# A change to a kernel

A Trainium2 kernel in Tile. Each change is traced through the code before it is run; then its result is given, and at the end why.

## The inputs

The reference program's inputs, by name, type and shape:

~~~text
x: float32 [2, 512, 64, 32]
L0_conv_Wq: float32 [576, 512]
L0_conv_Wk: float32 [576, 512]
L0_conv_Wv: float32 [512, 512]
L0_conv_Wout: float32 [512, 512]
L0_conv_bout: float32 [512]
L1_attn_Wqkv: float32 [512, 1536]
L1_attn_Wout: float32 [512, 512]
L1_attn_bout: float32 [512]
L1_attn_conv_w: float32 [8, 1, 33, 1]
L1_ffn_qidx: int32 [512, 512]
L1_ffn_scales: float32 [4096]
L1_ffn_W: float32 [512, 512]
~~~

## The kernel

This version passes the check below. Parts that the changes do not touch are left out, as marked.

~~~python
from contextlib import ExitStack
import numpy as np
import concourse.bass as bass
import concourse.tile as tile
from concourse import bass_isa, mybir
from concourse._compat import with_exitstack
from concourse.masks import make_identity
F32 = mybir.dt.float32
I32 = mybir.dt.int32
AF = mybir.ActivationFunctionType
ALU = mybir.AluOpType
AX = mybir.AxisListType
P = 128
B, C, H, W = 2, 512, 64, 32
S = H * W
KC = C // P
HEADS, D = 8, 64
NPAIR = HEADS // 2
TB = 512
NTB = S // TB
# ... lines 21 to 23 left out
KER, HALO = 33, 16
# ... lines 25 to 49 left out
):
    nc = tc.nc
    dram = ctx.enter_context(tc.tile_pool(name="dram", bufs=1, space=bass.MemoryType.DRAM))
    const = ctx.enter_context(tc.tile_pool(name="const", bufs=1))
    small = ctx.enter_context(tc.tile_pool(name="small", bufs=4))
# ... lines 55 to 134 left out
        pp = sc_bank(f"pp_{name}")
# ... lines 136 to 174 left out
    with ExitStack() as a_ctx:
        w0 = a_ctx.enter_context(tc.tile_pool(name="w0", bufs=1))
        xpool = a_ctx.enter_context(tc.tile_pool(name="xb0", bufs=5))
        qopool = a_ctx.enter_context(tc.tile_pool(name="qo0", bufs=NPAIR))
# ... lines 179 to 202 left out
        for b in range(B):
# ... lines 204 to 208 left out
                qo = qopool.tile([P, S], F32, tag="qo", name=f"qo0_{b}_{hp}")
# ... lines 210 to 241 left out
            for t in range(NTB):
                toks = slice(t * TB, (t + 1) * TB)
# ... lines 244 to 258 left out
    band = keep.tile([P, HEADS, BANDW], F32, name="band")
# ... lines 260 to 266 left out
    with ExitStack() as b_ctx:
        with tc.tile_pool(name="bandrow", bufs=1) as brow:
# ... lines 269 to 313 left out
        for hp in range(NPAIR):
# ... lines 315 to 428 left out
    qopool = ctx.enter_context(tc.tile_pool(name="qo1", bufs=NPAIR))
    for b in range(B):
# ... lines 431 to 436 left out
        with ExitStack() as c_ctx:
            w1 = c_ctx.enter_context(tc.tile_pool(name=f"w1_{b}", bufs=2))
            kvpool = c_ctx.enter_context(tc.tile_pool(name=f"kv1_{b}", bufs=1))
            ppool = c_ctx.enter_context(tc.tile_pool(name=f"p1_{b}", bufs=2))
            for hp in range(NPAIR):
                w = load_qkv(w1, hp, 3, f"c_{b}_{hp}")
                qo = qopool.tile([P, S], F32, tag="qo", name=f"qo1_{b}_{hp}")
# ... lines 444 to 453 left out
                def second3(i, p):
                    h, t = divmod(i, 2)
                    values_of(ppool, p, S, lambda c: v[:, c, h, :], y[:, h, t, :], f"3_{b}_{hp}_{i}")
                pending = None
                for i in range(4):
                    h, t = divmod(i, 2)
                    rows_h = slice(h * D, (h + 1) * D)
                    p = weights_of(
                        ppool, qL[b][hp][rows_h, t * P : (t + 1) * P], kT[rows_h, :], S, f"3_{b}_{hp}_{i}"
                    )
                    if pending is not None:
# ... lines 465 to 480 left out
                def first1(i):
                    p = ppool.tile([P, 2, 2, LM], F32, tag="p", name=f"p1_{b}_{hp}_{i}")
                    nm = small.tile([P, 2, 2], F32, tag="nm4", name=f"nm1_{b}_{hp}_{i}")
                    for h in range(2):
                        rows_h = slice(h * D, (h + 1) * D)
                        sc = sc_bank(f"sc1_{b}_{hp}_{i}_{h}").rearrange("p (t n) -> p t n", n=LM)
                        for t in range(2):
                            st = 2 * i + t
                            nc.tensor.matmul(
                                sc[:, t, :], lhsT=qo[rows_h, st * P : (st + 1) * P],
# ... lines 491 to 498 left out
                def second1(i, p):
# ... lines 500 to 506 left out
                    for t in range(2):
                        st = 2 * i + t
                        name = f"1_{b}_{hp}_{st}"
                        acc = ms_bank(f"acc_{name}")
                        av = acc[:, : 2 * (D + 1)].rearrange("p (h d) -> p h d", h=2)
                        conv = acc[:, 256 : 256 + P]
# ... lines 513 to 537 left out
                        into_columns(o, qo[:, st * P : (st + 1) * P], name)
                pending = None
                for i in range(NST // 2):
                    p = first1(i)
                    if pending is not None:
# ... lines 543 to 545 left out
        with ExitStack() as d_ctx:
            w2 = d_ctx.enter_context(tc.tile_pool(name=f"w2_{b}", bufs=1))
            xpool = d_ctx.enter_context(tc.tile_pool(name=f"xb1_{b}", bufs=3))
            lnpool = d_ctx.enter_context(tc.tile_pool(name=f"ln1_{b}", bufs=2))
            wo1_sb = w2.tile([P, NPAIR, C], F32, name=f"wo1_sb{b}")
            nc.sync.dma_start(wo1_sb, chunked(wo1))
            for t in range(NTB):
                toks = slice(t * TB, (t + 1) * TB)
                xb = xpool.tile([P, KC, TB], F32, tag="xb", name=f"x1_{b}_{t}")
                nc.sync.dma_start(xb, chunked(x1_d[b])[:, :, toks])
# ... lines 556 to 563 left out
                        )
                    nc.vector.tensor_tensor(xb[:, m, :], fp, xb[:, m, :], ALU.add)
                nc.gpsimd.dma_start(chunked(out[b])[:, :, toks], xb)
SAFE = 60.0
GROUP = 2
Q = P // 4
CUBE = 0.25 ** (1.0 / 3.0)
BAND = P + 2 * HALO
ORDER = "1omnonmmnomomnnm2mnoonmnmnmoomnnm3mnoonmnmmnoomnnmnmmmnmnmmmnmmmmnmnmmmm"
# ... lines 573 to 579 stand in the diff
PREFETCH = 36
TABLE = (
    (1, 2, 3, 4, 6, 7), (1, 2, 3, 4, 5, 6, 7, 10, 11, 18, 19, 20), (1, 2, 3, 4, 5, 6, 7, 10, 11, 22, 23, 24),
    (18, 19, 20, 21, 22, 23, 24, 26, 27, 28), (), (15, 16, 17, 18, 19, 22, 23, 24), (1, 2, 3, 4, 5, 6, 7, 8, 10, 11, 12, 13, 14, 15, 16, 18, 19, 20, 21, 22, 23, 24), (),
)
WAIT = 4
EARLY = KC - 1
NVS = 3, 3, 3, 1
FEW = (2, 1), (1, 2), (1, 1), (2, 2)
# ... lines 589 to 613 left out
):
    nc = tc.nc
    dram = ctx.enter_context(tc.tile_pool(name="dram1", bufs=1, space=bass.MemoryType.DRAM))
    const = ctx.enter_context(tc.tile_pool(name="const1", bufs=1))
    small = ctx.enter_context(tc.tile_pool(name="small1", bufs=2))
    banks = ExitStack()
    ps = banks.enter_context(tc.tile_pool(name="ps1", bufs=2, space=bass.MemoryType.PSUM))
    qopool = ctx.enter_context(tc.tile_pool(name="qo1", bufs=NPAIR + 1))
    apool = ctx.enter_context(tc.tile_pool(name="a1", bufs=2))
    lpool = ctx.enter_context(tc.tile_pool(name="l1", bufs=1))
    both = ExitStack()
    xpool = both.enter_context(tc.tile_pool(name="x1", bufs=NTB))
# ... lines 626 to 628 left out
    wpool0 = only0.enter_context(tc.tile_pool(name="w0", bufs=1))
    x1_d = dram.tile([B, C, S], F32, name="x1_fd")
    xh_d = dram.tile([B, C, S], F32, name="xh_fd")
    mT_d = dram.tile([P, KC, C], F32, name="mT_fd")
    wl_d = dram.tile([P, EARLY, C], F32, name="wl_fd")
    k_d = dram.tile([B, NPAIR, P, S], F32, name="k_fd")
    v_d = dram.tile([B, NPAIR, P, S], F32, name="v_fd")
    X_d = dram.tile([B, NPAIR, 2, P, 2, LM], F32, name="X_fd")
    e_d = dram.tile([2, NPAIR, P, S], F32, name="e_fd")
    q_d = dram.tile([B, NPAIR, P, S], F32, name="q_fd")
    o_d = dram.tile([B, NPAIR, P, S], F32, name="o_fd")
# ... lines 640 to 645 left out
        return ps.tile([P, 512], F32, tag="pp", name=name)
# ... lines 647 to 661 left out
    def row_of(name):
        return apool.tile([P, TB], F32, tag="rinv", name=name, bufs=3)
# ... lines 664 to 675 left out
    def sums_of(rs, acc):
        for h in range(2):
            for j in range(2):
                lo = h * D + j * Q
                nc.tensor.matmul(
                    rs[lo : lo + Q, :LM], lhsT=ones[:, :Q], rhs=acc[:, h, j * LM : (j + 1) * LM],
                    start=True, stop=True,
                )
    def spread(dst, few):
        for h in range(2):
            for to in range(2):
                for j in range(2):
                    lo, src = h * D + to * Q, h * D + j * Q
                    nc.sync.dma_start(dst[lo : lo + Q, j * LM : (j + 1) * LM], few[src : src + Q, :])
    def advance(gens, n=1, whole=False):
        made, i = 0, 0
        while made < n and i < len(gens):
            got = next(gens[i], gens)
            if got is gens:
                gens.pop(i)
            elif got is GAP:
                i += 1
            elif got is REST:
# ... lines 699 to 704 left out
        for _ in gen:
            pass
    def gap(n=1):
        for _ in range(n):
# ... lines 709 to 715 left out
    def load_w0(kind, b, hp, queue=nc.sync):
        w, cols = {"q": wq0, "k": wk0, "v": wv0}[kind], slice(hp * P, (hp + 1) * P)
# ... lines 718 to 720 left out
    def load_we0(kind, hp, queue=nc.sync):
        w, cols = {"q": wq0, "k": wk0}[kind], slice(hp * P, (hp + 1) * P)
# ... lines 723 to 729 left out
    def load_x(src, b, name, first=0, n=NTB):
        tiles = []
# ... lines 732 to 747 left out
    def blocks_of(w1, w2):
        lo, hi = slice(0, 2), slice(2, 4)
        return {1: w1[:, lo, :], 2: w1[:, hi, :], 4: w2[:, hi, :]}
    def sums_of_blocks(w1, w2, few, s4):
        lo, hi = slice(0, 2), slice(2, 4)
# ... lines 753 to 758 left out
    class Tokens:
        def __init__(self, name, x0, x1):
            lo, hi = slice(0, 2), slice(2, 4)
            self.name, self.x0, self.x1 = name, x0, x1
            self.of = {1: x0[:, lo, :], 2: x0[:, hi, :], 3: x1[:, hi, :]}
        def begin(self):
            soon.extend(lambda m=m: self.sum(m) for m in (5, 6, 7, 4))
        def sum(self, m):
            if m in self.of:
                return
            lo, hi = slice(0, 2), slice(2, 4)
# ... lines 770 to 787 left out
    class Heads0:
        def __init__(self, b, hp):
            self.b, self.hp = b, hp
            self.name = f"f0_{b}_{hp}"
            self.plain = (b, hp) in ((0, 0), (1, 1))
            self.couple = (b, hp) in ((0, 1), (1, 2))
            self.coupled = (b, hp) in ((0, 2), (1, 3))
            self.order = (1, 0) if (b, hp) in ((0, 2), (1, 2)) else (0, 1)
            self.n_units = 13 if b else 15 if self.plain else 14
            if self.plain:
                kinds = "qk" if b == 0 else "kq"
                self.uses = [(kind, t) for kind in kinds for t in range(NTB)]
            else:
                self.uses = [(kind, 2 * tp + t) for tp in self.order for kind, t in (("k", 0), ("k", 1), ("q", 1), ("q", 0))]
            self.w, self.we, self.ws, self.e, self.ft = {}, {}, {}, {}, {}
            self.leads = (b, hp) in ((0, 1), (0, 2))
# ... lines 804 to 810 left out
        def load_v(self):
            if self.couple:
                w = qopool.tile([P, S], F32, tag="qo", name=f"wv_{self.name}")
                w = w.rearrange("p (j k n) -> p j k n", j=4, k=KC)
                for j in range(2):
                    cols = slice((self.hp + j) * P, (self.hp + j + 1) * P)
                    nc.sync.dma_start(w[:, j], chunked(wv0[:, cols]))
                w1, w2, few, s4 = (w[:, j] for j in range(4))
# ... lines 819 to 822 left out
        def begin(self):
            self.k = kvpool.tile([P, S], F32, tag="k", name=f"k_{self.name}")
            if self.coupled:
                return
            if self.couple:
                v = qopool.tile([P, S], F32, tag="qo", name=f"v_{self.next.name}")
                self.next.v = v.rearrange("p (c d) -> p c d", d=P)
            self.v = kvpool.tile([P, NST, P], F32, tag="v", name=f"v_{self.name}")
        def queries(self):
            self.q = qopool.tile([P, S], F32, tag="qo", name=f"q_{self.name}")
        def few(self, kinds, copy=nc.vector.tensor_copy):
# ... lines 834 to 870 left out
        def combine_w(self):
            wk, wq = self.w["k"], self.w["q"]
            lo, hi = slice(0, 2), slice(2, 4)
            few = wpool0.tile([P, KC, P], F32, tag="s", name=f"s_{self.name}")
            s4 = wpool0.tile([P, 2, P], F32, tag="s4", name=f"s4_{self.name}")
            self.ws = sums_of_blocks(wk, wq, few, s4)
        def combine_v(self):
            self.wvs = sums_of_blocks(*self.vs)
        def products(self, tp, part, after):
            name = f"{self.name}_{tp}"
            def product(to, m, start=True):
                need0(part, m)
                w, x = self.ws[m], part.of[m]
                for k in range(2):
                    nc.tensor.matmul(
                        to, lhsT=w[:, k, :], rhs=x[:, k, :],
                        start=start and k == 0, stop=k == 1, skip_group_check=True,
                    )
            def other(m):
                to = bank(f"pc{m}_{name}")
# ... lines 891 to 895 left out
            def begin(kind, t, bank):
                nc.vector.tensor_tensor(piece(kind, t), bank, self.e[kind, 2 * tp + t], ALU.add)
                if self.leads and tp != self.order[0]:
                    self.next.embed()
                else:
                    self.embed()
# ... lines 902 to 930 left out
        def values_of_two(self, tp, part, after):
            name = f"v_{self.name}_{tp}"
            def product(to, m, start=True):
# ... lines 934 to 936 left out
                for j in range(TB // P):
                    cols = slice(j * P, (j + 1) * P)
# ... lines 939 to 952 left out
            def begin(i, t, bank):
                nc.scalar.copy(piece(i, t), blocks(bank))
# ... lines 955 to 985 left out
        def units(self, xbs, parts, after=None, ready=None):
# ... lines 987 to 1066 left out
            def most(i, m):
# ... lines 1068 to 1093 left out
    def residual_units(b, t, xb, oTs, wo_sb, bias, name):
        toks = slice(t * TB, (t + 1) * TB)
# ... lines 1096 to 1109 left out
    def deviation(name):
        return apool.tile([P, TB], F32, tag="rstd", name=f"rstd_{name}", bufs=1)
    def statistics(xb, xn, part, name, squares, row, apart=False, back_to_exp=False):
# ... lines 1113 to 1126 left out
        for i, other in enumerate(others):
            to = sq[:, i * n : (i + 1) * n, :]
# ... lines 1129 to 1141 left out
    def norm0_steps(b, t, xb, xn, part, apart=False, halves=False):
        toks = slice(t * TB, (t + 1) * TB)
# ... lines 1144 to 1155 left out
    def finish0_units(b, oTs, others, outs_done):
# ... lines 1157 to 1163 left out
        def few(n):
# ... lines 1165 to 1188 left out
    def attention0(hd, filler, needed, n, before):
        steps = [(t, c) for t in range(NTB) for c in range(NST)]
        av, acc, first, late = None, None, None, None
# ... lines 1192 to 1207 left out
        def add(step, p):
            nonlocal acc, first
            t, c = step
            if c == 0:
                first = p
                acc = apool.tile([P, 2, TB], F32, tag="acc", name=f"acc_{hd.name}_{t}")
            else:
                nc.vector.tensor_tensor(acc, first if c == 1 else acc, p, ALU.add)
        def values(step, pp, its_acc):
# ... lines 1217 to 1220 left out
            for r in range(2):
                keys = slice(r * D, (r + 1) * D)
                for h in range(2):
                    half = slice(h * D, (h + 1) * D)
# ... lines 1225 to 1237 left out
        def inverse(t, acc):
            o, few = hd.q[:, t * TB : (t + 1) * TB], acc[:, 0, :LM]
# ... lines 1240 to 1249 left out
        for i in range(0, len(steps), GROUP):
# ... lines 1251 to 1258 left out
            pending = [(step, p, acc) for step, p in group]
# ... lines 1260 to 1267 left out
            if soon and not burst:
                soon.pop(0)()
            elif not burst and i // GROUP in table:
                advance(ffn_map)
        while needed in filler:
# ... lines 1273 to 1278 left out
    def table_rows(k, sc_sb, to, qi, qf, hits):
# ... lines 1280 to 1286 left out
        nc.vector.tensor_scalar(to, qf, 0.0, NF4[0], ALU.is_equal, ALU.mult)
        yield
        for i, level in enumerate(NF4):
            if i and level:
                hit = hits[i % len(hits)]
                nc.vector.tensor_scalar(hit, qf, float(i), level, ALU.is_equal, ALU.mult)
                nc.vector.tensor_tensor(to, to, hit, ALU.add)
            yield
        for j in range(C // 64):
            blk = to[:, j * 64 : (j + 1) * 64]
# ... lines 1297 to 1309 left out
    def feed_forward_map():
# ... lines 1311 to 1323 left out
        for m in range(KC):
# ... lines 1325 to 1329 left out
            row = row_of(f"mT_{m}")
# ... lines 1331 to 1337 left out
    def start_scale():
        m2 = small.tile([P, 2], F32, name="m2")
        for j, s in enumerate((rsum, csum)):
# ... lines 1341 to 1353 left out
    class Combined:
        def __init__(self, x0, x1, room):
            self.x0, self.x1, self.room = x0, x1, room
        def sums(self):
            lo, hi = slice(0, 2), slice(2, 4)
            x0, x1 = self.x0, self.x1
            t1, t2, t3, t4 = self.room(x1[:, lo, :])
            self.of = {1: x0[:, lo, :], 2: x0[:, hi, :], 3: x1[:, hi, :]}
            def call(m, out, a, b):
                def run():
                    nc.vector.tensor_tensor(out, a, b, ALU.subtract)
                    self.of[m] = out
                return run
            return [
                call(5, t1, x1[:, lo, :], x0[:, lo, :]),
                call(6, t2, x1[:, hi, :], t1),
                call(7, t3, x1[:, hi, :], x1[:, lo, :]),
# ... lines 1371 to 1376 stand in the diff
        def load_w(self, j, w=None):
            if w is None:
                w = wpool1.tile([P, KC, P], F32, tag="w", name=f"w{j}_{self.name}")
            lo = j * HEADS * D + self.hp * P
            nc.sync.dma_start(w, chunked(wqkv[:, lo : lo + P]))
# ... lines 1382 to 1388 stand in the diff
            lo, hi = slice(0, 2), slice(2, 4)
            self.ws = {1: wk[:, lo, :], 2: wk[:, hi, :], 4: wq[:, hi, :]}
            def room(name):
                return row_of(f"{name}_{self.name}").rearrange("p (k n) -> p k n", k=4)
            def call(m, out, a, b, op=ALU.subtract):
                def run():
                    to, *of = (f() if callable(f) else f for f in (out, a, b))
                    nc.vector.tensor_tensor(to, *of, op)
                    self.ws[m] = to
                return run
            def first():
                self.few = room("s")
                return self.few[:, lo, :]
            return [
                call(5, first, wq[:, lo, :], wq[:, hi, :], ALU.add),
                call(6, lambda: self.few[:, hi, :], lambda: self.ws[5], wk[:, lo, :]),
                call(7, wq[:, lo, :], wk[:, lo, :], wq[:, lo, :]),
                call(3, lambda: room("s4")[:, lo, :], wk[:, hi, :], lambda: self.ws[6]),
            ]
        def begin_landmarks(self, parts):
            self.marked = [False, False]
            self.big = small.tile([P, 2, parts], F32, tag="big", name=f"big_{self.name}", bufs=3)
            self.L = [
                lmpool.tile([P, LM], F32, tag=f"L{j}", name=f"L{j}_{self.name}") for j in range(2)
            ]
# ... lines 1414 to 1418 left out
        def stored(self, j, part, tokens, toks, scale=True):
            marks = slice(toks.start // POOL, toks.stop // POOL)
            nc.sync.dma_start((q_d, k_d)[j][self.b, self.hp][:, toks], tokens)
            def sums():
                nc.vector.tensor_reduce(
                    self.L[j][:, marks], tokens.rearrange("p (m l) -> p m l", l=POOL), AX.X, ALU.add
                )
            def most():
                nc.vector.tensor_reduce(
                    self.big[:, j, part : part + 1], tokens, AX.X, ALU.max, apply_absolute_value=True
                )
            scaled = [lambda: self.scaled(j)] if scale and toks.stop == S else []
            return [sums, *scaled, most]
        def bounds(self):
            most = small.tile([P, 4], F32, tag="most", name=f"most_{self.name}", bufs=3)
            nc.vector.tensor_reduce(most[:, :2], self.big, AX.X, ALU.max)
            for j in range(2):
                nc.vector.tensor_reduce(
                    most[:, 2 + j : 3 + j], self.L[j], AX.X, ALU.max, apply_absolute_value=True
                )
            c = B * NPAIR + 2 * self.i
            nc.vector.tensor_tensor(bound[:, c : c + 1], most[:, 2:3], most[:, 1:2], ALU.mult)
            nc.vector.scalar_tensor_tensor(
                bound[:, c + 1 : c + 2], most[:, :1], D**-0.5, most[:, 3:], ALU.mult, ALU.mult
            )
        def two(self, kind, name):
            name = f"{name}_{self.i}"
            if self.b == 0 and ITEMS[0][-1] != str(self.hp):
# ... lines 1447 to 1450 left out
        def attend(self):
# ... lines 1452 to 1469 left out
            def calls(h):
# ... lines 1471 to 1484 left out
            (n0, s0, r0), (n1, s1, r1) = calls(0), calls(1)
            return [n0, s0, n1, s1, r0, r1]
        def gram(self, h):
# ... lines 1488 to 1491 left out
            for t in range(2):
                pr = bank(f"pr_{i}_{h}_{t}")
                cols = slice(t * P, LM + 1)
                for k in range(2):
                    nc.tensor.matmul(
                        pr[:, cols],
                        lhsT=X[h][:, k, t * P : (t + 1) * P],
                        rhs=X[h][:, k, cols],
# ... lines 1500 to 1502 left out
                nc.scalar.copy(a[:, t, cols], pr[:, cols])
                nc.sync.dma_start(A_d[self.b, self.hp, h][:, t, t * P :], a[:, t, t * P : LM])
            nc.vector.tensor_copy(csum[:, i, 2 * h : 2 * h + 2], a[:, :, LM])
        def prefetch_k(self):
            self.k = kvpool.tile([P, S], F32, tag="v", name=f"k2_{self.name}")
            nc.sync.dma_start(self.k, k_d[self.b, self.hp])
            self.L = [lmpool.tile([P, LM], F32, tag="L0", name=f"L0_2_{self.name}")]
# ... lines 1510 to 1513 left out
            self.band = lmpool.tile([P, 2, BAND], F32, tag="band", name=f"band_{self.name}", bufs=1)
# ... lines 1515 to 1517 left out
        def attn3_begin(self):
            acc = zpool.tile([P, 2, 2, LM + 1], F32, tag="Q", name=f"acc3_{self.name}")
            acc = acc.rearrange("p h a b -> p (h a b)")[:, :1024]
# ... lines 1521 to 1543 left out
        def attn3_values(self, s):
            for j in range(2):
                c = 2 * s + j
                for h in range(2):
                    half = slice(h * D, (h + 1) * D)
# ... lines 1549 to 1564 left out
        def landmarks_values(self):
# ... lines 1566 to 1590 left out
            A = zpool.tile([P, 2, 2, LM + 1], F32, tag="Q", name=f"A_{self.name}")
            self.A = [A[:, h] for h in range(2)]
            for h in range(2):
                for t in range(2):
                    cols = slice(t * P, LM)
# ... lines 1596 to 1606 left out
        def convolution(self, o):
            self.o = o
            for t in range(NTB):
                toks = slice(t * TB, (t + 1) * TB)
                cv = bank(f"cv_{self.name}_{t}")
                near = [c for c in range(4 * t - 1, 4 * t + 5) if 0 <= c < NST]
                for c in near:
                    at = c * P - HALO - t * TB
                    lo, hi = max(0, -at), min(BAND, TB - at)
                    for h in range(2):
                        half = slice(h * D, (h + 1) * D)
# ... lines 1618 to 1640 left out
        def iteration_start(self):
# ... lines 1642 to 1645 left out
            for h in range(2):
                for t in range(2):
                    cols = slice(t * P, LM)
                    nc.vector.tensor_scalar(
                        self.M[h][:, t, cols], self.A[h][:, t, cols], zs[:, 1:], None, ALU.mult
# ... lines 1651 to 1670 left out
        def pinv(self, chunk, last):
# ... lines 1672 to 1683 left out
            def less(out, scale, m, pr):
                nc.vector.scalar_tensor_tensor(out, m, scale, pr, ALU.mult, ALU.subtract)
            def less_in_blocks(out, scale, m, pr):
                for t in range(2):
                    cols = slice(t * P, LM + D)
                    less(out[:, t, cols], scale, m[:, t, cols], pr[t])
# ... lines 1690 to 1705 left out
            for i, scale in enumerate((7.0 * CUBE, 15.0 * CUBE**2, 13.0 * CUBE**3)):
                self.product_transposed(wide, src, M, f"{i}")
                last(2 * i)
                tp = self.into_rows(wide, bank(f"tp_{i}_{self.name}"))
                dst = self.u if i == 2 else R[0][:, :, i * P : (i + 1) * P]
                for h in range(2):
                    half = slice(h * D, (h + 1) * D)
                    src[h] = dst[:, :, half]
                    less(src[h], scale, M[h][:, :, LM:], tp[:, :, half])
                last(2 * i + 1)
        def attn1_scores(self, t, j):
# ... lines 1717 to 1720 left out
            for h, sc in enumerate(scs):
# ... lines 1722 to 1726 left out
            for h, sc in enumerate(scs):
                nc.scalar.activation(p[:, h, :], sc, AF.Exp, scale=D**-0.5)
        def attn1_add(self, t):
            acc = self.acc1[t] = apool.tile([P, 2, 512], F32, tag="acc", name=f"acc1_{self.name}_{t}")
            nc.vector.tensor_tensor(acc, self.p1[t, 0], self.p1[t, 1], ALU.add)
        def attn1_values(self, t):
            av = self.av1[t] = side_bank(1, f"av1_{self.name}_{t}")
            for j in range(2):
                for h in range(2):
                    half = slice(h * D, (h + 1) * D)
                    nc.tensor.matmul(
                        av[half, :], lhsT=self.u[:, j, half], rhs=self.p1[t, j][:, h, :],
# ... lines 1739 to 1741 left out
            rs = bank(f"rs1_{self.name}_{t}")
            sums_of(rs, self.acc1[t])
            nc.scalar.copy(self.acc1[t][:, 0, :LM], rs[:, :LM])
        def attn1_inverse(self, t):
            few = self.acc1[t][:, 0, :LM]
            nc.vector.reciprocal(few, few)
            self.rinv1 = row_of(f"rinv1_{self.name}_{t}")
            spread(self.rinv1, few)
        def attn1_end(self, t):
# ... lines 1751 to 1770 stand in the diff
            self.b, self.t, self.os, self.xb, self.xn = b, t, os, xb, xn
            self.name = f"g_{b}_{t}"
            toks = slice(t * TB, (t + 1) * TB)
            if t_by_t:
                nc.gpsimd.dma_start(xb, chunked(x1_d[b])[:, :, toks])
                return
            for m in range(KC):
                nc.sync.dma_start(xb[:, m, :], chunked(x1_d[b])[:, m, toks])
        def out_units(self):
            units = residual_units(self.b, self.t, self.xb, self.os, wo_sb, b1_sb, self.name)
            for _ in range(KC - 1):
                next(units)
                yield
            self.xn = self.xn()
            part = self.xn[:, 0, :]
            nc.vector.tensor_tensor(part, self.xb[:, 0, :], self.xb[:, 1, :], ALU.add)
            nc.vector.tensor_tensor(part, part, self.xb[:, 2, :], ALU.add)
            next(units)
            yield
        def steps(self, row, apart=False):
            xb, xn = self.xb, self.xn
            part = xn[:, 0, :]
            nc.vector.tensor_tensor(part, part, xb[:, 3, :], ALU.add)
            yield
            mean = bank(f"mean_{self.name}")
            nc.tensor.matmul(mean, lhsT=mean_w, rhs=part, start=True, stop=True)
            wide = mean.unsqueeze(1).to_broadcast([P, 2, TB])
            for half in (slice(0, 2), slice(2, 4)):
                nc.vector.tensor_tensor(xn[:, half, :], xb[:, half, :], wide, ALU.subtract)
            yield
            sq = apool.tile([P, 2, TB], F32, tag="acc", name=f"sq_{self.name}")
            nc.scalar.activation(sq, xn[:, :2, :], AF.Square)
            total, left = sq[:, 0, :], sq[:, 1, :]
            nc.vector.tensor_tensor(total, total, left, ALU.add)
            other = row_of(f"sq_{self.name}")
            nc.scalar.activation(other, xn[:, 2, :], AF.Square)
            nc.scalar.activation(left, xn[:, 3, :], AF.Square)
            if apart:
                yield
            for one in (other, left):
# ... lines 1811 to 1830 left out
        def map_units(self, bank_of, parts=1):
            def rest(m, fp, cols):
                xb, toks = self.xb, slice(self.t * TB + cols.start, self.t * TB + cols.stop)
                y = row_of(f"y_{self.name}_{m}_{cols.start}")[:, cols]
                nc.vector.tensor_tensor(y, fp[:, cols], self.rstd[:, cols], ALU.mult)
                nc.vector.tensor_tensor(xb[:, m, cols], y, xb[:, m, cols], ALU.add)
                nc.sync.dma_start(chunked(out[self.b])[:, m, toks], xb[:, m, cols])
            last = None
            for m in range(KC):
                fp = bank_of(m, f"fp_{self.name}_{m}")
                n = TB // (parts if m == KC - 1 else 1)
                for lo in range(0, TB, n):
                    cols = slice(lo, lo + n)
                    for k in range(KC):
                        nc.tensor.matmul(
                            fp[:, cols], lhsT=mT[:, k, m * P : (m + 1) * P], rhs=self.xn[:, k, cols],
                            start=k == 0, stop=k == KC - 1,
                        )
                    if last is not None:
                        rest(*last)
                    last = m, fp, cols
                yield
            rest(*last)
    def finish1_units(b, os, early):
        product = lambda m, name: bank(name)
        for t in range(NTB - 1):
# ... lines 1857 to 1861 left out
            if t + 2 < NTB:
                yield from f.map_units(product)
        yield from outs_early[0]
        maps, last = f.map_units(product), early.pop()
        steps = last.steps(lambda: deviation(last.name), True)
# ... lines 1867 to 1874 left out
        yield from last.map_units(product)
# ... lines 1876 to 1888 left out
    def units_of(n, ready=None):
        after = parts_for(1)[0] if n == 0 else None
        return heads[n].units(xbs, None if plain(n) else parts_for(n), after, ready)
# ... lines 1892 to 1896 left out
    for n, (b, hp) in enumerate(todo[:-1]):
        nb, nhp = todo[n + 1]
        if nb != b:
            xbs = load_x(x, nb, "x0")
            soon.extend([lambda: None] * WAIT)
            parts_for(n + 1)[0].begin()
        nxt = heads[n + 1]
        if n == NPAIR:
            outs_done = []
            units = finish0_units(b - 1, last_oTs, units_of(n + 1, lambda: len(outs_done) == NTB), outs_done)
            next(units)
        else:
            units = units_of(n + 1)
        if n == NPAIR + 1:
            ffn_map.append(feed_forward_map())
        end = attention0(cur, [units], units, n, end)
        oTs.append(cur.q)
        if n == 3:
            while ffn_map:
                advance(ffn_map)
            wo_sb = loaded.pop()
# ... lines 1918 to 1922 left out
    wpool1 = both.enter_context(tc.tile_pool(name="w1", bufs=3))
    lmpool = both.enter_context(tc.tile_pool(name="lm1", bufs=2))
# ... lines 1925 to 1929 left out
    pairs = [[Pair(b, hp) for hp in range(NPAIR)] for b in range(B)]
    xhs = load_x(xh_d, 0, "xh")
    pairs[0][0].begin()
    def first_room(tp):
        def room(x1lo):
            t1, t2, t4 = (tpool.tile([P, 2, TB], F32, tag=f"t{j}", name=f"t{j}_early_{tp}") for j in (1, 2, 4))
            t3 = block_of(mpool, "m", "t3_early")[:, :2, :] if tp else x1lo
            return t1, t2, t3, t4
        return room
    def first_products():
        pair = pairs[0][0]
        pair.begin_landmarks(2)
        soon.extend(parts_early[1].sums() + pair.combine_w())
        yield
        for tp in (1, 0):
            part = parts_early[tp]
            if tp:
                d = kvpool.tile([P, S], F32, tag="k", name=f"kq_{pair.name}_{tp}")
            else:
                d = kvpool.tile([P, S], F32, tag="v", name=f"kq_{pair.name}_{tp}")
            d = d.rearrange("p (j t n) -> p j t n", j=2, t=2)
            def product(to, m, start=True):
                while m not in pair.ws or m not in part.of:
                    soon.pop(0)()
                w, x = pair.ws[m], part.of[m]
                for k in range(2):
                    nc.tensor.matmul(
                        to, lhsT=w[:, k, :], rhs=x[:, k, :],
                        start=start and k == 0, stop=k == 1, skip_group_check=True,
                    )
            def other(m):
                to = bank(f"pc{m}_{pair.name}_{tp}")
                product(to, m)
                return to
            def begin(row, t, bank):
                nc.scalar.copy(d[:, row, t, :], bank)
# ... lines 1966 to 1968 left out
            begin(0, 0, pc)
# ... lines 1970 to 1974 left out
            begin(0, 1, pc)
            begin(1, 1, pc)
# ... lines 1977 to 1985 left out
            begin(1, 0, pc)
            add(1, 0, pu)
            for row in range(2):
                toks = slice(tp * 2 * TB, (tp + 1) * 2 * TB)
                sums, *_, most = pair.stored(1 - row, tp, d[:, row].rearrange("p t n -> p (t n)"), toks, False)
                soon.extend([sums, most])
            if tp:
                soon[:0] = parts_early[0].sums()
            yield
            yield REST
        soon.extend([lambda j=j: pair.scaled(j) for j in range(2)])
        soon.append(pair.bounds)
    parts_early = [Combined(*xhs[2 * tp : 2 * tp + 2], first_room(tp)) for tp in range(2)]
    units = first_products()
    next(units)
    attention0(cur, [units], units, len(BURSTS) - 1, end)()
# ... lines 2002 to 2016 stand in the diff
                        start=start and n + k == 0, stop=k == 1, skip_group_check=True,
                    )
        def chained(self, m, row, t):
            self.product(self.u, m, m == 1)
            nc.scalar.copy(self.d[:, row, t, :], self.u)
        def add(self, bank, row, t):
            d = self.d[:, row, t, :]
            nc.vector.tensor_tensor(d, bank, d, ALU.add)
# ... lines 2025 to 2031 stand in the diff
            later.extend(calls)
            last_of_all.append(last)
    later, last_of_all = [], []
    def one():
        (later or last_of_all).pop(0)()
    def some(n=1):
        for _ in range(n):
            if later or last_of_all:
                one()
    def until(ready):
        while not ready():
            one()
    def products(units, banks_of, between, meanwhile, at_end):
        def need(u, m):
            until(lambda: m in u.pair.ws and m in u.part.of)
        def chained(u, m, row, t):
            need(u, m)
            u.chained(m, row, t)
            some()
        def fourth(u):
            chained(u, 4, 1, 0)
            u.done(0)
        def third(u):
            need(u, 3)
            u.product(u.b, 3, False)
# ... lines 2057 to 2070 stand in the diff
            yield
            if last:
                fourth(last)
                yield
            u.product(u.c, 2)
            some()
            u.add(u.c, 0, 0)
            between(u, 2)
            yield
            yield from meanwhile(u, 2)
            if last:
                third(last)
# ... lines 2083 to 2090 left out
            chained(u, 7, 1, 1)
            between(u, 7)
            u.add(u.b, 1, 1)
            yield
            yield from meanwhile(u, 7)
            last = u
        fourth(last)
        yield
        at_end()
# ... lines 2100 to 2111 stand in the diff
        def begin(item):
# ... lines 2113 to 2124 stand in the diff
            else:
                until(lambda: prev.attended)
                for h in range(2):
                    prev.gram(h)
                    yield
                if early and u.pair is items[-1]:
                    start_scale()
# ... lines 2132 to 2147 stand in the diff
        until(lambda: not units[-1].left)
    next_xhs, over = [], False
    def load_next(tp):
        assert over
        if tp:
            return
        next_xhs.extend(load_x(xh_d, 1, "xh", 2, 2))
        parts[:] = [Combined(*next_xhs[2 * tp : 2 * tp + 2], beside_second) for tp in range(2)]
        later.extend(parts[0].sums())
    def beside_second(x1lo):
        flat = [qopool.tile([P, S], F32, tag="qo", name=f"t{j}_second") for j in range(2)]
        return [t[:, lo : lo + 2 * TB].rearrange("p (k n) -> p k n", k=2) for t in flat for lo in (0, 2 * TB)]
    def beside_first(x1lo):
        few = [exps(f"t{j}_first").rearrange("p a b -> p (a b)") for j in (1, 2, 4)]
        t1, t2, t4 = (t.rearrange("p (k n) -> p k n", k=2) for t in few)
        return t1, t2, x1lo, t4
    parts = [parts_early[0], Combined(*xhs[2:], beside_first)]
    def banks_first(name):
        return values_bank(f"pu_{name}"), *(scores_bank(f"p{i}_{name}")[:, 0, :] for i in "cb")
# ... lines 2167 to 2173 stand in the diff
    later.extend(parts[1].sums())
    more = [others(items[0], list(parts), banks_first, pairs[0][0], items[1][0], load_next)]
    b = B - 1
    def as_block(tile):
        return tile.rearrange("p a b -> p (a b)").rearrange("p (k n) -> p k n", k=KC)
    xbs_ = [
        block_of(lpool, "xr", "xr_f0_1"),
        as_block(kvpool.tile([P, NST, P], F32, tag="v", name="xr_f0_2")),
    ]
    xns_ = [block_of(lpool, "xn", "xn_f0_1"), block_of(mpool, "m", "xn_f0_2")]
    def norm0(t):
        part = apool.tile([P, 2, TB], F32, tag="acc", name=f"part_f0_{t}")
        return norm0_steps(b, t, xbs_[t % 2], xns_[t % 2], part, True)
# ... lines 2187 to 2190 left out
    for _ in out0(0):
        some()
    norms, outs = [], []
    def norm_of_all():
        for t in range(NTB):
# ... lines 2196 to 2206 left out
    for c in ORDER:
# ... lines 2208 to 2211 left out
        elif c == "o":
            if next(outs[0]) == KC - 1:
                drain(outs.pop())
        else:
            outs.append((m for m, _ in enumerate(out0(int(c)))))
    over = True
    for t, tag in enumerate(("xr", "xn")):
# ... lines 2219 to 2223 left out
    zpool = both.enter_context(tc.tile_pool(name="z1", bufs=1))
    banks.close()
    ps = ctx.enter_context(tc.tile_pool(name="ps2", bufs=4, space=bass.MemoryType.PSUM))
    todo = pairs[1] + pairs[0]
    def convolution(n):
        name = f"o_{todo[n].name}"
        return todo[n].convolution(qopool.tile([P, S], F32, tag="qo", name=name) if n <= NPAIR else late_buffer(name))
    def second_of_first():
        pair = todo[0]
        yield from pair.attn3()
        landmarks, start, conv = pair.landmarks_values(), pair.start_values(), convolution(0)
        for part in (landmarks, conv, conv, landmarks, start, conv, conv):
            next(part)
# ... lines 2237 to 2242 left out
    later.extend(items[1][0].combine_w())
    later.extend(parts[1].sums())
    first = second_of_first()
    def first_starts():
        for _ in first:
            some(2)
        todo[0].iteration_start()
    for i, _ in enumerate(others(items[1], parts, banks_second, None if items[0][-1] is not pairs[0][-1] else pairs[0][-1], None, early=first_starts)):
# ... lines 2251 to 2259 left out
        if i >= PREFETCH + 6 and i % 2:
            next(first, None)
    halves = small.tile([P, P], F32, name="halves_f", bufs=1)
    nc.gpsimd.memset(halves, 0.0)
    nc.gpsimd.memset(halves[:D, :D], 1.0)
    nc.gpsimd.memset(halves[D:, D:], 1.0)
    until(lambda: not later + last_of_all)
    def check_bounds():
        n_bounds = 3 * B * NPAIR
        bp = bank("bp_f")
        nc.tensor.matmul(bp[:, :n_bounds], lhsT=halves, rhs=bound, start=True, stop=True)
# ... lines 2271 to 2277 left out
    todo[0].prefetch1(kvpool.tile([P, S], F32, tag="k", name="q2_first"))
    finish, early, outs_early = [], [], []
    for n, pair in enumerate(todo):
        before = todo[n - 1] if n else None
        after = todo[n + 1] if n + 1 < len(todo) else None
        if n == NPAIR + 3:
            xb = as_block(kvpool.tile([P, NST, P], F32, tag="v", name="xb_g_early"))
            xn = lambda: as_block(kvpool.tile([P, NST, P], F32, tag="v", name="xn_g_early"))
            early.append(Finish1(1, NTB - 1, [p.o for p in todo[:NPAIR]], xb, xn, True))
# ... lines 2287 to 2290 left out
        if n:
            pair.prefetch1(kvpool.tile([P, S], F32, tag="k", name=f"q2_{pair.name}"))
        def turn(c, i):
            if n >= NPAIR:
                at = min(4 * c, 4 * NTB + 2 * (c - NTB)) + i
# ... lines 2296 to 2341 left out
        def last(i):
            nonlocal start
            for part in LAST.split("|")[i] if after else "":
                if part == "l":
                    drain(landmarks)
                    start = after.start_values()
                else:
                    next({"c": conv, "s": start}[part])
            if i == 0 and n + 2 < len(todo):
                todo[n + 2].prefetch_k()
            if before:
                if i == 0:
                    before.attn1_scores(n_ones, 0)
                    before.attn1_scores(n_ones, 1)
                    before.attn1_add(n_ones)
                if i == 1:
                    before.attn1_values(n_ones)
                if i == 2:
                    before.attn1_sums(n_ones)
                if i == 3:
                    before.attn1_inverse(n_ones)
                if i == 5 and not after:
                    before.attn1_end(n_ones)
            if i == 5:
                pair.attn1_scores(0, 0)
                pair.attn1_scores(0, 1)
                if after:
                    after.iteration_start()
            turn(NTB + 1, i)
# ... lines 2371 to 2374 left out
        pair, ended = todo[-1], []
# ... lines 2376 to 2393 left out
        xb = as_block(qopool.tile([P, NST, P], F32, tag="qo", name=f"xb_g_0_{t}"))
        xn = lambda: block_of(lpool, ("xn", "xr")[t % 2], f"xn_g_0_{t}")
        return Finish1(0, t, [p.o for p in todo[NPAIR:]], xb, xn)
    def turns(units, *others):
        for other in others:
            next(units if other is None else other)
        drain(units)
# ... lines 2401 to 2469 left out
    time = np.stack([np.cos(theta), np.sin(theta)], axis=1).reshape(2 * nt, W)
# ... lines 2471 to 2508 left out
~~~

## The check

Each version is built for the chip and then run in the instruction-level simulator with its race detector on. The run must end, and the outputs must be finite and agree with the reference within bounds. A version can fail by a data race, a semaphore race, a deadlock, NaN or inf, wrong values, a read of memory that it has not written, or a refusal by the build. The simulator fills memory that was never written with NaN and refuses most reads of bytes that still belong to an earlier tile. Tile gives a tile its slot at its first write; tiles of one tag take their slots in the order in which the code first writes them, while other ready work may be reordered; a deadlock over slots is found when the kernel is built.

## Change 1, to the kernel above

~~~diff
--- before.py
+++ after.py
@@ -573,7 +573,7 @@
 TURNS = "000020000210100001001111|300100000000111020100020|300011001000100000221110|310020001100200010021122"
 OUTS = "000000000100001010000000"
 LAST = "c|c|l|sc|cs|"
-ITEMS = "12345", "041235"
+ITEMS = "12v3", "0123v"
 TAIL = "1f1ffnf11fffa11faff1ff1faf11fas11bsbs11bbt"
 GAP = object()
 REST = object()
@@ -1371,6 +1371,7 @@
                 call(4, t4, x0[:, hi, :], t2),
             ]
     class Pair:
+        halves = 1
         def __init__(self, b, hp):
             self.b, self.hp, self.i = b, hp, b * NPAIR + hp
             self.name = f"1_{b}_{hp}"
@@ -1382,7 +1383,7 @@
             return w
         def begin(self):
             self.w = {j: self.load_w(j) for j in (1, 0)}
-        def operands(self, w, x):
+        def operands(self, w, x, half):
             return [(slice(0, TB), [(w[:, k, :], x[:, k, :]) for k in range(2)])]
         def combine_w(self):
             wk, wq = self.w[1], self.w[0]
@@ -1751,20 +1752,56 @@
             rinv, toks = self.rinv1, slice(t * TB, (t + 1) * TB)
             nc.vector.tensor_tensor(rinv, self.av1[t], rinv, ALU.mult)
             nc.gpsimd.tensor_tensor(self.o[:, toks], self.o[:, toks], rinv, ALU.add)
-    class Couple(Pair):
-        def __init__(self, b, hp):
-            self.b, self.hp, self.name = b, hp, f"v_{b}_{hp}"
+    class Values(Pair):
+        halves = 2
+        def __init__(self, b):
+            self.b, self.name = b, f"v_{b}"
         def begin(self):
-            self.w = {1 - j: pairs[self.b][self.hp + j].load_w(2) for j in range(2)}
-        def operands(self, w, x):
-            parts = [slice(j * P, (j + 1) * P) for j in range(TB // P)]
-            return [(part, [(x[:, k, part], w[:, k, :]) for k in range(2)]) for part in parts]
+            w = qopool.tile([P, S], F32, tag="qo", name=f"w_{self.name}")
+            w = w.rearrange("p (j g k n) -> p j g k n", j=2, g=2, k=KC)
+            self.w = {1 - j: w[:, j] for j in range(2)}
+            for j in range(2):
+                for g in range(2):
+                    pairs[self.b][2 * g + j].load_w(2, w[:, j, g])
+        def operands(self, w, x, half):
+            return [
+                (slice(j * 2 * P, (j + 1) * 2 * P), [
+                    (x[:, k, (2 * half + j) * P : (2 * half + j + 1) * P], w[:, :, k, :]) for k in range(2)
+                ])
+                for j in range(2)
+            ]
+        def combine_w(self):
+            w1, w2 = self.w[1], self.w[0]
+            lo, hi = slice(0, 2), slice(2, 4)
+            self.ws = {1: w1[:, :, lo, :], 2: w1[:, :, hi, :], 4: w2[:, :, hi, :]}
+            def call(m, out, a, b, op=ALU.subtract):
+                def run():
+                    to, *of = (f() if callable(f) else f for f in (out, a, b))
+                    nc.vector.tensor_tensor(to, *of, op)
+                    self.ws[m] = to
+                return run
+            def room(name):
+                w = wpool1.tile([P, KC, P], F32, tag="w", name=f"{name}_{self.name}")
+                return w.rearrange("p (g k) n -> p g k n", g=2)
+            def last():
+                s4 = row_of(f"s4_{self.name}")
+                return s4.rearrange("p (g k n) -> p g k n", g=2, k=2)
+            return [
+                call(5, lambda: room("s5"), w2[:, :, lo, :], w2[:, :, hi, :], ALU.add),
+                call(6, lambda: room("s6"), lambda: self.ws[5], w1[:, :, lo, :]),
+                call(7, w2[:, :, lo, :], w1[:, :, lo, :], w2[:, :, lo, :]),
+                call(3, last, w1[:, :, hi, :], lambda: self.ws[6]),
+            ]
         def begin_landmarks(self, parts):
             pass
         def bounds(self):
             pass
-        def stored(self, j, part, tokens, toks):
-            nc.sync.dma_start(v_d[self.b, self.hp + 1 - j][:, toks], tokens)
+        def stored(self, j, part, tokens, half):
+            of = tokens.rearrange("p (t c g d) -> p t c g d", t=2, c=2, g=2)
+            for g in range(2):
+                to = v_d[self.b, 2 * g + 1 - j].rearrange("p (t c d) -> p t c d", t=NTB, d=P)
+                for t in range(2):
+                    nc.sync.dma_start(to[:, 2 * part + t, 2 * half : 2 * half + 2, :], of[:, t, :, g, :])
             return [lambda: None]
     class Finish1:
         def __init__(self, b, t, os, xb, xn, t_by_t=False):
@@ -2002,15 +2039,16 @@
     need_soon()
     oTs.append(cur.q)
     class Unit:
-        def __init__(self, pair, tp, part):
-            self.pair, self.tp, self.part = pair, tp, part
-            self.name = f"{pair.name}_{tp}"
+        def __init__(self, pair, tp, part, half):
+            self.pair, self.tp, self.part, self.half = pair, tp, part, half
+            self.name = f"{pair.name}_{tp}_{half}"
+            self.first, self.final = tp + half == 0, tp == 1 and half + 1 == pair.halves
         def begin(self, banks_of, tag):
             d = kvpool.tile([P, S], F32, tag=tag, name=f"kq_{self.name}")
             self.d, self.left = d.rearrange("p (j t n) -> p j t n", j=2, t=2), 2
             self.u, self.c, self.b = banks_of(self.name)
         def product(self, to, m, start=True):
-            for n, (cols, operands) in enumerate(self.pair.operands(self.pair.ws[m], self.part.of[m])):
+            for n, (cols, operands) in enumerate(self.pair.operands(self.pair.ws[m], self.part.of[m], self.half)):
                 for k, (left, right) in enumerate(operands):
                     nc.tensor.matmul(
                         to[:, cols], lhsT=left, rhs=right,
@@ -2025,7 +2063,7 @@
         def done(self, j):
             toks = slice(self.tp * 2 * TB, (self.tp + 1) * 2 * TB)
             flat = self.d[:, 1 - j].rearrange("p t n -> p (t n)")
-            *calls, most = self.pair.stored(j, self.tp, flat, toks)
+            *calls, most = self.pair.stored(j, self.tp, flat, toks if self.pair.halves == 1 else self.half)
             def last():
                 most()
                 self.left -= 1
@@ -2057,14 +2095,14 @@
             some()
             u.add(u.b, 0, 1)
             u.done(1)
-            if u.tp == 1:
+            if u.final:
                 last_of_all.append(u.pair.bounds)
         last = None
         for n, u in enumerate(units):
             kept = 3 - u.pair.b
             if n >= kept:
                 until(lambda: not units[n - kept].left)
-            if u.tp == 0:
+            if u.first:
                 u.pair.begin_landmarks(2)
             u.begin(banks_of, "v" if n % kept == 2 else "k")
             chained(u, 1, 0, 0)
@@ -2100,12 +2138,15 @@
         third(last)
         yield
     def others(items, parts, banks_of, before, next_item, after=lambda tp: None, early=None):
-        units = [Unit(item, tp, part) for item in items for tp, part in enumerate(parts)]
+        units = [
+            Unit(item, tp, part, half)
+            for item in items for tp, part in enumerate(parts) for half in range(item.halves)
+        ]
         order = {item: n for n, item in enumerate(items)}
         fronts, at = {}, {}
         for n, item in enumerate(items):
             prev = items[n - 1] if n else before
-            if prev is not None and not isinstance(prev, Couple):
+            if prev is not None and not isinstance(prev, Values):
                 first, second = ((0, 7), (1, 2)) if early and n + 1 == len(items) else ((1, 2), (1, 7))
                 at[item, first] = prev, True
                 at[item, second] = prev, False
@@ -2113,12 +2154,12 @@
             item.begin()
             fronts[item] = item.combine_w()
         def meanwhile(u, m):
-            prev, first = at.get((u.pair, (u.tp, m)), (None, None))
+            prev, first = at.pop((u.pair, (u.tp, m)), (None, None))
             if prev is None:
                 return
             if first:
                 if early and u.pair is items[-1]:
-                    until(lambda: not units[-3].left)
+                    until(lambda: not units[-1 - 2 * items[-1].halves].left)
                 until(lambda: all(prev.marked))
                 later[:0] = prev.attend()
                 yield
@@ -2132,16 +2173,16 @@
         def between(u, m):
             n = order[u.pair]
             following = items[n + 1] if n + 1 < len(items) else None
-            if m == 2 and u.tp == 1:
+            if m == 2 and u.final:
                 if following:
                     begin(following)
                 elif next_item:
                     next_item.begin()
-            if m == 7 and u.tp == 1 and following:
+            if m == 7 and u.final and following:
                 later.extend(fronts[following][:3])
-            if m == 3 and not following and u.tp == 1:
+            if m == 3 and not following and u.tp == 1 and u.half == 0:
                 after(0)
-            if m == 3 and u.tp == 0 and n:
+            if m == 3 and u.first and n:
                 later.append(fronts[u.pair][3])
         yield from products(units, banks_of, between, meanwhile, early or (lambda: None))
         after(1)
@@ -2167,7 +2208,7 @@
     def banks_second(name):
         return product_bank(f"pu_{name}"), bank(f"pc_{name}"), bank(f"pb_{name}")
     def items_of(b):
-        return [Couple(b, 2 * int(c)  - 8) if c in "45" else pairs[b][int(c)] for c in ITEMS[b]]
+        return [Values(b) if c == "v" else pairs[b][int(c)] for c in ITEMS[b]]
     items = [items_of(b) for b in range(B)]
     items[0][0].begin()
     later.extend(items[0][0].combine_w())
~~~

### Trace

**Step 1. The diff, hunk by hunk.**
- `ITEMS` goes from `"12345", "041235"` to `"12v3", "0123v"`. It orders the work of batch 0 and batch 1.
- `Pair` gains `halves = 1`, and `operands` gains a `half` argument.
- `Couple` becomes `Values(b)`. It takes one `qo` tile for eight weight blocks, two `wpool1` tiles of tag `w`, one `rinv` row, and has its own `combine_w`, `operands` and `stored`, which writes `v_d`.
- `Unit` gains `half`, `first` and `final`, and `done` passes `half` to `Values`.
- `products` uses `u.final` and `u.first`.
- `others` builds units over `half`, uses `at.pop`, waits on `units[-1 - 2 * items[-1].halves]`, and gates `between` on `final`, `first` and `half`.
- `items_of` builds `Values(b)` for `v`.

**Step 2. Shapes in `Values`.** The `qo` tile has 2048 columns, and `j=2, g=2, k=4` leaves `n=128`. `room` splits `[P,4,128]` into `g=2, k=2`. `row_of` has 512 columns, so `g=2, k=2` leaves `n=128`. `x[:, k, (2*half+j)*P : ...]` is `[128,128]`, and `w[:, :, k, :]` is `[128,2,128]`, 256 moving elements into `to[:, cols]`, 256 columns. The sizes agree and stay inside one bank. The Trainium skill does not say whether the builder wants equal ranks here, and no printed line shows a refusal.

**Step 3. Accumulation in one bank.** `start=start and n + k == 0` sets the first flag only for `n=0, k=0`. For `n=1` the bits of columns 256–511 were cleared by that first matmul, since the Trainium skill's PSUM page gives the zero region as the whole 2 KiB bank. The first write there overwrites and `k=1` adds. This closes.

**Step 4. Layout written to `v_d`.** For `tp=1, half=1, t=1, c=1, g=1`, the source column block is token chunk 2*half+c = 3 of token block 3. The destination is `to[:, 2*part+t, 2*half+c, :]` = block 3, chunk 3. Row 0 holds `self.w[1]` = `w[:, 0]`, pairs 0 and 2; `done(1)` stores `self.d[:, 0]` into `v_d[b, 2*g + 1 - 1]`, the same pairs. The values land in the right places.

**Step 5. Unit bookkeeping.** Batch 0 has 2+2+4+2 = 10 units (5·2 = 10 before). Batch 1 has 4·2+4 = 12, as before. For batch 1, `units[-1 - 4]` = `units[7]`, the last unit of pair 3, which is the old `units[-3]` in meaning. `at.pop` makes the attend run once although two units share `(tp, m)`. After the change `items[0][-1]` is `pairs[0][3]`, so `before` becomes that pair, and its attend moves into the second phase. No count breaks here.

**Step 6. Tag `w`, three slots.** In batch 0 the order is wk1, wq1, wk2, wq2, s5, s6, wk3, wq3. s5 takes wq1's slot, and s6 takes wk2's, whose last reader is product 2 of the unit before. wq3 waits for s6, last read by product 6 of the same item, which does not need wq3. No cycle is visible.

**Step 7. Tag `qo`, five slots, second phase.** `beside_second` makes two tiles for each of two parts, four in all, read by every item of batch 1. `o_` of `convolution(0)` is a fifth and `w_v_1` now a sixth. `w_v_1` is loaded at `m == 2` of unit 7. Could this cycle? If `o_` is written first, `w_v_1` waits for tiles that the `v` item itself must release, a cycle. If `w_v_1` is first, `o_` can take a slot of part 0 after unit 9. Which comes first depends on how many steps `attn3` yields, and those lines are left out. The suspicion stays possible, not certain.

**Step 8. Who writes `v_d[1]`, and when is it read?** Before, `ITEMS[1]` was `"041235"`: `Couple(1, 0)` was the second item, units 2 and 3, so values of pairs 0 and 1 were stored early. Now `v` comes last, units 8 to 11, and `Values(1).stored` is the only printed write of `v_d[1]`; the last of those stores follows the last units.

The reader is `second_of_first`: `pair = todo[0]` with `todo = pairs[1] + pairs[0]`, so `pairs[1][0]`, and it starts with `yield from pair.attn3()`. `attn3_values` multiplies by the values of that pair, and `v_d[1, 0]` is their store. The line that loads them is left out.

**Step 9. The step numbers.** The loop runs `next(first, None)` when `i >= PREFETCH + 6 and i % 2`, so from `i = 43`. Count the printed yields of `products`: one after product 1, one after `fourth`, one after product 2, one after product 7, so at least 4 a unit. Twelve units give at least 47, plus the two at the end. Each attend adds at least three (`yield` after `attend`, one per `gram`), for five predecessors: 15 more. The total is at least 64.

Unit 8 starts no earlier than about step 43 on this minimum count, and the last values land near the end, past step 60. So `first` takes about ten steps or more before the stores of `Values(1)` are all in the code, and hidden yields only widen that window.

**Step 10. Can the scheduler save it?** Tile orders accesses by the code's order. A read of `v_d[1, 0]` coded before its store has no earlier writer to wait for; the store becomes the later access and waits for the read. `v_d` is one DRAM tile already written for batch 0, so it has its place, and the read is not refused for lack of an address. It brings in bytes that no instruction has written.

With the old order, units 2 and 3 ended well before `i = 43`, so the constant `PREFETCH = 36` fitted that order. `PREFETCH` is unchanged.

**Step 11. Batch 0.** `v_d[0]` is written in the first phase, and `pairs[0]` stand in `todo` only from place 4. `w_v_0` takes a fifth `qo` slot beside four `oTs`. Both close.

**Step 12. Weighing.** The strongest fault is the moved values item: the third attention of `pairs[1][0]` is coded from step 43, before `Values(1)` has stored its tokens, so it reads unwritten DRAM, filled with NaN. Second is a slot cycle over `qo`, which would show at the build, but rests on hidden yield counts. The forecast is a read of memory never written.

Verdict before the run: it reads memory that it has not written, or goes out of bounds (chance of passing: 12 in 100).

### Result

The version deadlocked.

~~~text
DeadlockException: Deadlock detected!
Tile band_1_1_1_10766 (needed by I-10767, InstDMACopy from kernel.py::1518) is waiting for a slot of tag 'band' of pool 'lm1' (bufs=1); all of that tag's slots are held by band_1_1_0_10035.
Tile A_1_1_0_10445 (needed by I-10446, InstDMACopy from kernel.py::1597) is waiting for a slot of tag 'Q' of pool 'z1' (bufs=1); all of that tag's slots are held by acc3_1_1_0_10094.
Tile L0_2_1_1_2_11149 (needed by I-11150, InstDMACopy from kernel.py::1511) is waiting for a slot of tag 'L0' of pool 'lm1' (bufs=2); all of that tag's slots are held by L0_1_1_3_10182, L0_2_1_1_1_10758.
Tile o_1_1_0_10345 (needed by I-10378, InstTensorCopy from kernel.py::1628) is waiting for a slot of tag 'qo' of pool 'qo1' (bufs=5); all of that tag's slots are held by t0_second_9696, t0_second_9737, t1_second_9697, t1_second_9738, w_v_1_10312.
Tile pr_6_1_0_10394 (needed by I-10395, InstMatmult from kernel.py::1497) is waiting for a slot of tag 'pp' of pool 'ps2' (bufs=4); all of that tag's slots are held by cv_1_1_0_0_10367, pb_1_1_3_1_0_10280, pr_6_0_0_10383, pr_6_0_1_10388.
If the tiles on a line above must be live at the same time, raise bufs= for their tag or give some of them another tag.
  line 2546, in kernel: with tile.TileContext(nc) as tc:
~~~

## Trying a fix

Step 7 named tag `qo`, but cleared the order that occurred. The four `t0_second`/`t1_second` tiles and `w_v_1` hold all five slots, so `o_1_1_0` waits. Its copy would free `cv_1_1_0_0`, one of four `pp` banks; `pr_6_1_0` waits for a bank, and the units that release the `second` tiles are coded behind it. The `ITEMS` line sets this off: `Values(1)` comes last, with its weights in `qo`. More slots would not cure it: by steps 8 to 10 the values of pair (1, 0) are stored too late, a fault likely hidden here. Batch 1 needs early values for pair (1, 0), and a last item during which pair 3 attends, hence two values items. Batch 0 keeps the joined item, placed last, so no extra attend shifts the steps that `PREFETCH` counts.

~~~diff
--- before.py
+++ after.py
@@ -574,5 +574,5 @@
 OUTS = "000000000100001010000000"
 LAST = "c|c|l|sc|cs|"
-ITEMS = "12v3", "0123v"
+ITEMS = "123v", "041235"
 TAIL = "1f1ffnf11fffa11faff1ff1faf11fas11bsbs11bbt"
 GAP = object()
@@ -1753,5 +1753,20 @@
             nc.vector.tensor_tensor(rinv, self.av1[t], rinv, ALU.mult)
             nc.gpsimd.tensor_tensor(self.o[:, toks], self.o[:, toks], rinv, ALU.add)
-    class Values(Pair):
+    class Couple(Pair):
+        def __init__(self, b, hp):
+            self.b, self.hp, self.name = b, hp, f"v_{b}_{hp}"
+        def begin(self):
+            self.w = {1 - j: pairs[self.b][self.hp + j].load_w(2) for j in range(2)}
+        def operands(self, w, x, half):
+            parts = [slice(j * P, (j + 1) * P) for j in range(TB // P)]
+            return [(part, [(x[:, k, part], w[:, k, :]) for k in range(2)]) for part in parts]
+        def begin_landmarks(self, parts):
+            pass
+        def bounds(self):
+            pass
+        def stored(self, j, part, tokens, toks):
+            nc.sync.dma_start(v_d[self.b, self.hp + 1 - j][:, toks], tokens)
+            return [lambda: None]
+    class Values(Couple):
         halves = 2
         def __init__(self, b):
@@ -1793,8 +1808,4 @@
                 call(3, last, w1[:, :, hi, :], lambda: self.ws[6]),
             ]
-        def begin_landmarks(self, parts):
-            pass
-        def bounds(self):
-            pass
         def stored(self, j, part, tokens, half):
             of = tokens.rearrange("p (t c g d) -> p t c g d", t=2, c=2, g=2)
@@ -2147,5 +2158,5 @@
         for n, item in enumerate(items):
             prev = items[n - 1] if n else before
-            if prev is not None and not isinstance(prev, Values):
+            if prev is not None and not isinstance(prev, Couple):
                 first, second = ((0, 7), (1, 2)) if early and n + 1 == len(items) else ((1, 2), (1, 7))
                 at[item, first] = prev, True
@@ -2181,5 +2192,5 @@
             if m == 7 and u.final and following:
                 later.extend(fronts[following][:3])
-            if m == 3 and not following and u.tp == 1 and u.half == 0:
+            if m == 3 and not following and u.final:
                 after(0)
             if m == 3 and u.first and n:
@@ -2209,5 +2220,9 @@
         return product_bank(f"pu_{name}"), bank(f"pc_{name}"), bank(f"pb_{name}")
     def items_of(b):
-        return [Values(b) if c == "v" else pairs[b][int(c)] for c in ITEMS[b]]
+        def item(c):
+            if c == "v":
+                return Values(b)
+            return Couple(b, 2 * int(c) - 8) if c in "45" else pairs[b][int(c)]
+        return [item(c) for c in ITEMS[b]]
     items = [items_of(b) for b in range(B)]
     items[0][0].begin()
~~~

Batch 1 returns to the passing order: `qo` holds four `second` tiles and `o_1_1_0`, and values of pairs 0 and 1 are stored early. Batch 0 again has ten units and four attends, and `load_next` falls in the tenth unit, so `assert over` should hold. New risks: `w_v_0` now lives until the end of batch 0, s5 and s6 precede the weights of pair (1, 0) in tag `w`, and the joined layout has not yet been compared with the reference. None shows a cycle. Chance of passing: 77 in 100.

The patched version passed the check.

The run confirms that the patched version orders without a slot cycle and that its values agree, joined batch 0 included; it was not run on a chip. The patch cures the fault but gives up the joined item in batch 1. `"123v"` and the `u.final` gate were not tested alone. That the copy into `o_1_1_0` frees `cv_1_1_0_0` is inferred from the message, because that part of `convolution` is left out; why `pr_6_0_0` and `pr_6_0_1` still held their banks is not printed. That `load_next` falls in the tenth unit also rests on a left-out line, the call of `between` for `m == 3`. That more `qo` slots would not cure the version rests on the late stores of `Values(1)`, which no run reached.

## Why change 1 failed

A tile that finds its tag full must not be needed, directly or through other waits, by the work that frees a slot. The message and `bufs=NPAIR + 1` show a case that breaks this rule, and Tile keeps the first writes of a tag in the code's order. Before the change, `Couple.begin` called `load_w(2)` without a tile, so the value weights lay in tag `w` of `wpool1`, and the convolution's output had the fifth `qo` slot.

On a chip. The build stops while the instructions are being ordered, so no program exists and nothing reaches a chip.

The trace in hindsight. Step 7 counted the sixth tile for five slots and let the cycle go: "If `w_v_1` is first, `o_` can take a slot of part 0 after unit 9". That assumed that units 8 and 9 can run while `o_` waits. The printed code and the message speak against it: `cv = bank(...)` shares tag `pp` with each unit's `pc_` and `pb_` and with `pr_`, and `ps2` has `bufs=4`.

Step 12 then put an unwritten read above a deadlock, although the build finds a slot cycle before any read runs.

Steps 8 to 10 are not refuted. `acc3_1_1_0_10094` precedes `w_v_1_10312`, and `yield from pair.attn3()` precedes the convolution, so pair (1, 0) likely reads `v_d[1]` before its stores; the line that loads the values is left out, and no run reached it. In the patched version `Couple(1, 0)` is again the second item.

To carry over. When a change puts a new tile under a full tag, count the live tiles against `bufs`. If one must wait, check that the instructions which free a slot do not wait, directly or through slots of other tags such as PSUM banks, for work that itself waits on that same tile.
